# Last groups' MLP layers: reordered tail on TensorE and ScalarE, freed lookup banks taken for layers 2 and 3, and the last pair load split over three DMA queues

A Trainium2 kernel in raw Bass, reviewed for correctness before it was run.

## The reference

~~~python
import numpy as np
import jax
import jax.numpy as jnp
def _softmax(x, axis=-1):
    return jax.nn.softmax(x, axis=axis)
def _gelu(x):
    return jax.nn.gelu(x, approximate=True)
def _silu(x):
    return jax.nn.silu(x)
def _sigmoid(x):
    return jax.nn.sigmoid(x)
def _layernorm(x, axis=-1, eps=1e-05):
    m = jnp.mean(x, axis=axis, keepdims=True)
    v = jnp.var(x, axis=axis, keepdims=True)
    return (x - m) / jnp.sqrt(v + eps)
def _scatter_add(tgt, idx, src, axis=0):
    return tgt.at[idx].add(src)
def _segment_sum(src, seg, n):
    return jax.ops.segment_sum(src, seg, n)
kernel_name = 'mk_dlrm_tower_d1_rec_r8_e22437'
def setup_inputs(seed: int=0):
    np.random.seed(seed)
    _w = jnp.asarray
    def _rec_inputs():
        import jax
        import jax.numpy as jnp
        _tk = jax.random.key(seed)
        ids = jnp.stack([jax.random.randint(jax.random.fold_in(_tk, 200 + f), (2048,), 0, v, jnp.int32) for f, v in enumerate([12500, 12500, 1250, 125000, 12500, 12500, 1250, 12500, 1000, 1000, 1000, 1000, 12500, 1250, 12500, 1000, 1000, 1000, 1000, 1000, 12500, 12500, 1250, 1000, 1000, 1000])], axis=1)
        tbl_0 = 0.05 * jax.random.normal(jax.random.fold_in(_tk, 500 + 0), (12500, 128), jnp.float32)
        tbl_1 = 0.05 * jax.random.normal(jax.random.fold_in(_tk, 500 + 1), (12500, 128), jnp.float32)
        tbl_2 = 0.05 * jax.random.normal(jax.random.fold_in(_tk, 500 + 2), (1250, 128), jnp.float32)
        tbl_3 = 0.05 * jax.random.normal(jax.random.fold_in(_tk, 500 + 3), (125000, 128), jnp.float32)
        tbl_4 = 0.05 * jax.random.normal(jax.random.fold_in(_tk, 500 + 4), (12500, 128), jnp.float32)
        tbl_5 = 0.05 * jax.random.normal(jax.random.fold_in(_tk, 500 + 5), (12500, 128), jnp.float32)
        tbl_6 = 0.05 * jax.random.normal(jax.random.fold_in(_tk, 500 + 6), (1250, 128), jnp.float32)
        tbl_7 = 0.05 * jax.random.normal(jax.random.fold_in(_tk, 500 + 7), (12500, 128), jnp.float32)
        tbl_8 = 0.05 * jax.random.normal(jax.random.fold_in(_tk, 500 + 8), (1000, 128), jnp.float32)
        tbl_9 = 0.05 * jax.random.normal(jax.random.fold_in(_tk, 500 + 9), (1000, 128), jnp.float32)
        tbl_10 = 0.05 * jax.random.normal(jax.random.fold_in(_tk, 500 + 10), (1000, 128), jnp.float32)
        tbl_11 = 0.05 * jax.random.normal(jax.random.fold_in(_tk, 500 + 11), (1000, 128), jnp.float32)
        tbl_12 = 0.05 * jax.random.normal(jax.random.fold_in(_tk, 500 + 12), (12500, 128), jnp.float32)
        tbl_13 = 0.05 * jax.random.normal(jax.random.fold_in(_tk, 500 + 13), (1250, 128), jnp.float32)
        tbl_14 = 0.05 * jax.random.normal(jax.random.fold_in(_tk, 500 + 14), (12500, 128), jnp.float32)
        tbl_15 = 0.05 * jax.random.normal(jax.random.fold_in(_tk, 500 + 15), (1000, 128), jnp.float32)
        tbl_16 = 0.05 * jax.random.normal(jax.random.fold_in(_tk, 500 + 16), (1000, 128), jnp.float32)
        tbl_17 = 0.05 * jax.random.normal(jax.random.fold_in(_tk, 500 + 17), (1000, 128), jnp.float32)
        tbl_18 = 0.05 * jax.random.normal(jax.random.fold_in(_tk, 500 + 18), (1000, 128), jnp.float32)
        tbl_19 = 0.05 * jax.random.normal(jax.random.fold_in(_tk, 500 + 19), (1000, 128), jnp.float32)
        tbl_20 = 0.05 * jax.random.normal(jax.random.fold_in(_tk, 500 + 20), (12500, 128), jnp.float32)
        tbl_21 = 0.05 * jax.random.normal(jax.random.fold_in(_tk, 500 + 21), (12500, 128), jnp.float32)
        tbl_22 = 0.05 * jax.random.normal(jax.random.fold_in(_tk, 500 + 22), (1250, 128), jnp.float32)
        tbl_23 = 0.05 * jax.random.normal(jax.random.fold_in(_tk, 500 + 23), (1000, 128), jnp.float32)
        tbl_24 = 0.05 * jax.random.normal(jax.random.fold_in(_tk, 500 + 24), (1000, 128), jnp.float32)
        tbl_25 = 0.05 * jax.random.normal(jax.random.fold_in(_tk, 500 + 25), (1000, 128), jnp.float32)
        _rk = jax.random.fold_in(_tk, 7)
        r_dense_features = -0.000520686 + 1.00062 * jax.random.normal(jax.random.fold_in(_rk, 101), (2048, 128), jnp.float32)
        W_top1 = 0.0405887 * jax.random.normal(jax.random.fold_in(_tk, 801), (607, 512), jnp.float32)
        W_top2 = 0.0441942 * jax.random.normal(jax.random.fold_in(_tk, 802), (512, 256), jnp.float32)
        W_top3 = 0.0625 * jax.random.normal(jax.random.fold_in(_tk, 803), (256, 1), jnp.float32)
        b_top1 = jnp.zeros((512,), jnp.float32)
        b_top2 = jnp.zeros((256,), jnp.float32)
        return (r_dense_features, ids, tbl_0, tbl_1, tbl_2, tbl_3, tbl_4, tbl_5, tbl_6, tbl_7, tbl_8, tbl_9, tbl_10, tbl_11, tbl_12, tbl_13, tbl_14, tbl_15, tbl_16, tbl_17, tbl_18, tbl_19, tbl_20, tbl_21, tbl_22, tbl_23, tbl_24, tbl_25, W_top1, b_top1, W_top2, b_top2, W_top3)
    r_dense_features, ids, tbl_0, tbl_1, tbl_2, tbl_3, tbl_4, tbl_5, tbl_6, tbl_7, tbl_8, tbl_9, tbl_10, tbl_11, tbl_12, tbl_13, tbl_14, tbl_15, tbl_16, tbl_17, tbl_18, tbl_19, tbl_20, tbl_21, tbl_22, tbl_23, tbl_24, tbl_25, W_top1, b_top1, W_top2, b_top2, W_top3 = _rec_inputs()
    def _L0_rec_setup():
        import jax, jax.numpy as jnp
        import numpy as np
        F = 26
        N = F + 1
        _TRIU_I, _TRIU_J = np.triu_indices(N, k=1)
        key = jax.random.key(seed)
        k1, k2 = jax.random.split(key)
        B, D = (2048, 128)
        dense_features = jax.random.normal(k1, (B, D), dtype=jnp.float32)
        sparse_features = jax.random.normal(k2, (B, F, D), dtype=jnp.float32)
        return {'dense_features': dense_features, 'sparse_features': sparse_features}
    _L0_rec_all = _L0_rec_setup()
    _L0_rec_in = {k: v for k, v in _L0_rec_all.items() if k in ()}
    del _L0_rec_all
    return {'r_dense_features': r_dense_features, 'ids': ids, 'tbl_0': tbl_0, 'tbl_1': tbl_1, 'tbl_2': tbl_2, 'tbl_3': tbl_3, 'tbl_4': tbl_4, 'tbl_5': tbl_5, 'tbl_6': tbl_6, 'tbl_7': tbl_7, 'tbl_8': tbl_8, 'tbl_9': tbl_9, 'tbl_10': tbl_10, 'tbl_11': tbl_11, 'tbl_12': tbl_12, 'tbl_13': tbl_13, 'tbl_14': tbl_14, 'tbl_15': tbl_15, 'tbl_16': tbl_16, 'tbl_17': tbl_17, 'tbl_18': tbl_18, 'tbl_19': tbl_19, 'tbl_20': tbl_20, 'tbl_21': tbl_21, 'tbl_22': tbl_22, 'tbl_23': tbl_23, 'tbl_24': tbl_24, 'tbl_25': tbl_25, 'W_top1': W_top1, 'b_top1': b_top1, 'W_top2': W_top2, 'b_top2': b_top2, 'W_top3': W_top3}
def reference(r_dense_features, ids, tbl_0, tbl_1, tbl_2, tbl_3, tbl_4, tbl_5, tbl_6, tbl_7, tbl_8, tbl_9, tbl_10, tbl_11, tbl_12, tbl_13, tbl_14, tbl_15, tbl_16, tbl_17, tbl_18, tbl_19, tbl_20, tbl_21, tbl_22, tbl_23, tbl_24, tbl_25, W_top1, b_top1, W_top2, b_top2, W_top3):
    import jax
    import jax.numpy as jnp
    def _L0_rec_ref(dense_features, sparse_features):
        import jax, jax.numpy as jnp
        import numpy as np
        F = 26
        N = F + 1
        _TRIU_I, _TRIU_J = np.triu_indices(N, k=1)
        combined = jnp.concatenate([dense_features[:, None, :], sparse_features], axis=1)
        interactions = jnp.einsum('bnd,bmd->bnm', combined, combined)
        interactions_flat = interactions[:, _TRIU_I, _TRIU_J]
        return jnp.concatenate([dense_features, interactions_flat], axis=1)
    e = jnp.stack([tbl_0[ids[:, 0]], tbl_1[ids[:, 1]], tbl_2[ids[:, 2]], tbl_3[ids[:, 3]], tbl_4[ids[:, 4]], tbl_5[ids[:, 5]], tbl_6[ids[:, 6]], tbl_7[ids[:, 7]], tbl_8[ids[:, 8]], tbl_9[ids[:, 9]], tbl_10[ids[:, 10]], tbl_11[ids[:, 11]], tbl_12[ids[:, 12]], tbl_13[ids[:, 13]], tbl_14[ids[:, 14]], tbl_15[ids[:, 15]], tbl_16[ids[:, 16]], tbl_17[ids[:, 17]], tbl_18[ids[:, 18]], tbl_19[ids[:, 19]], tbl_20[ids[:, 20]], tbl_21[ids[:, 21]], tbl_22[ids[:, 22]], tbl_23[ids[:, 23]], tbl_24[ids[:, 24]], tbl_25[ids[:, 25]]], axis=1)
    z = _L0_rec_ref(r_dense_features, e)
    z = z.reshape(z.shape[0], -1)
    h = jnp.concatenate([z, r_dense_features], axis=1)
    h = jnp.maximum(h @ W_top1 + b_top1, 0.0)
    h = jnp.maximum(h @ W_top2 + b_top2, 0.0)
    y = h @ W_top3
    return y
_drawn_inputs = setup_inputs
def setup_inputs(seed=0):
    import zlib
    import numpy as np
    out = dict(_drawn_inputs(seed))
    spreads = {'b_top1': (0.0, 0.1), 'b_top2': (0.0, 0.1)}
    factors = {}
    for name, (base, spread) in spreads.items():
        noise = np.random.default_rng([zlib.crc32(name.encode()), seed]).standard_normal(out[name].shape)
        drawn = base * np.exp(spread * noise) if base else spread * noise
        out[name] = jnp.asarray(drawn.astype(out[name].dtype))
    for name, factor in factors.items():
        out[name] = (out[name] * factor).astype(out[name].dtype)
    return out
~~~

## The kernel before

This version passed the check below.

~~~python
import numpy as np
import concourse.bass as bass
from concourse import mybir
from contextlib import ExitStack
P = 128
D = 128
TABLES = 26
FEATURES = TABLES + 1
LOOKED = [8, 9, 10, 11, 15, 16, 17, 18, 19, 23]
GATHERED = [k for k in range(TABLES) if k not in LOOKED]
ORDER = [0] + [1 + k for k in LOOKED] + [1 + k for k in GATHERED]
LOOKS = len(LOOKED)
LOOK_PAIRS = LOOKS // 2
ID_SLOTS = 5
AHEAD = 6
FIRST_GATHERED = 1 + LOOKS
PARTS = 8
UNIT_OF = 4
UNITS = len(GATHERED) // UNIT_OF
N = 256
TILES = N // P
TURNS = TILES * UNITS
ROW = 32
QUADS = P // ROW
IN_QUAD = N // QUADS
STEPS = 4
IN_STEP = IN_QUAD // STEPS
BLOCK = P // QUADS
RAWS = 3
SPREAD = 112
SHIFTS = (FEATURES - 1) // 2
CHUNK_I = 9
CHUNKS = FEATURES // CHUNK_I
CHUNK_ROWS = CHUNK_I * SHIFTS
WIDTH = FEATURES + SHIFTS
BANK = 512
H1 = 512
H2 = 256
L1 = H1 // P
L2 = H2 // P
def build(nc, dense_t, index_t, look_rows_t, tables, w1_dense, w1_pairs, b1, w2, b2, w3, y):
    fp32, fp32r, int32, int16 = mybir.dt.float32, mybir.dt.float32r, mybir.dt.int32, mybir.dt.int16
    ALU = mybir.AluOpType
    ACT = mybir.ActivationFunctionType
    batch = dense_t.shape[1]
    groups = batch // N
    table_rows = tables[LOOKED[0]].shape[0] // PARTS
    assert batch % N == 0 and all(tables[k].shape[0] == table_rows * PARTS for k in LOOKED)
    assert SPREAD < table_rows <= P and LOOKS % 2 == 0 and len(GATHERED) % UNIT_OF == 0 and FEATURES <= ROW
    assert TURNS == 8 and STEPS == 4 and LOOKS == 10 and AHEAD == 6 and groups > 3
    ctx = ExitStack()
    with ctx:
        def sbuf(name, shape, dt=fp32):
            return ctx.enter_context(nc.sbuf_tensor(name, shape, dt))
        def psum(name, shape):
            return ctx.enter_context(nc.psum_tensor(name, shape, fp32))
        def sem(name):
            return ctx.enter_context(nc.semaphore(name))
        table_high = sbuf("table_high", [P, LOOKS, PARTS, D], fp32r)
        table_low = sbuf("table_low", [P, LOOKS, PARTS, D], fp32r)
        match = [sbuf(f"match{b}", [P, PARTS, N], fp32r) for b in range(2)]
        look_ids = [sbuf(f"look_ids{b}", [P, 2, N], int16) for b in range(ID_SLOTS)]
        row_number = sbuf("row_number", [P, PARTS], int32)
        turned = [sbuf(f"turned{b}", [D, N * FEATURES + ROW - FEATURES]) for b in range(2)]
        rows = [sbuf(f"rows{b}", [P, len(GATHERED), D]) for b in range(2)]
        index = sbuf("index", [P, groups * TILES, len(GATHERED)], int32)
        grams = sbuf("grams", [P, FEATURES, IN_QUAD])
        pairs = sbuf("pairs", [P, 2, CHUNKS, N])
        hidden1 = sbuf("hidden1", [P, L1, N])
        hidden2 = sbuf("hidden2", [P, L2, N])
        dense = sbuf("dense", [D, batch])
        w1_dense_sum = sbuf("w1_dense_sum", [D, H1])
        w1_pairs_sb = sbuf("w1_pairs_sb", [P, CHUNKS, H1])
        w2_sb = sbuf("w2_sb", [P, L1, H2])
        w3_sb = sbuf("w3_sb", [P, L2])
        b1_sb = sbuf("b1_sb", [P, L1])
        b2_sb = sbuf("b2_sb", [P, L2])
        identity = sbuf("identity", [P, P])
        y_row = sbuf("y_row", [1, 2, N])
        raw = [place.rearrange("p a b -> p (a b)")[0:table_rows, 0:PARTS * D]
               for place in (grams[:], pairs[:].rearrange("p h c n -> p (h c) n"), hidden1[:])]
        w1_dense_second = hidden2[:].rearrange("p a b -> p (a b)")
        by_sample = [turned[b][:, 0:N * FEATURES].rearrange("d (n f) -> d n f", f=FEATURES) for b in range(2)]
        scratch = nc.dram_tensor("scratch", (QUADS, ROW, WIDTH, IN_QUAD), fp32).ap()
        look_ps = [psum(f"look_ps{b}", [P, 2, N]) for b in range(2)]
        mid_ps = [psum(f"mid_ps{b}", [P, BANK]) for b in range(3)]
        layer_banks = psum("layer_banks", [P, 2, 2, N])
        layer_ps = [layer_banks[:, b] for b in range(2)]
        raw_ps = layer_banks[:].rearrange("p b h n -> p (b h n)")[0:table_rows]
        row_number_ps = psum("row_number_ps", [P, PARTS])
        first_index_in = sem("first_index_in")
        index_in = sem("index_in")
        look_ids_in = [sem(f"look_ids_in{b}") for b in range(ID_SLOTS)]
        raw_in = [sem(f"raw_in{b}") for b in range(RAWS)]
        dense_in = [sem(f"dense_in{g}") for g in range(groups)]
        w1_dense_in = sem("w1_dense_in")
        weights_in = sem("weights_in")
        gathered = [[sem(f"gathered{b}_{u}") for u in range(UNITS)] for b in range(2)]
        zeroed = sem("zeroed")
        identity_made = sem("identity_made")
        row_numbers_made = sem("row_numbers_made")
        row_numbers_copied = sem("row_numbers_copied")
        pads_zeroed = sem("pads_zeroed")
        tables_high = sem("tables_high")
        raw_copied = sem("raw_copied")
        tables_split = sem("tables_split")
        weights_summed = sem("weights_summed")
        match_ready = sem("match_ready")
        look_done = sem("look_done")
        looked = sem("looked")
        dense_put = sem("dense_put")
        turn_done = sem("turn_done")
        gram_done = sem("gram_done")
        mid_out = sem("mid_out")
        scratch_in = sem("scratch_in")
        pairs_in = sem("pairs_in")
        last_chunk_in = sem("last_chunk_in")
        layer1_done = sem("layer1_done")
        hidden1_ready = sem("hidden1_ready")
        layer2_done = sem("layer2_done")
        hidden2_ready = sem("hidden2_ready")
        layer3_done = sem("layer3_done")
        y_copied = sem("y_copied")
        y_stored = [sem(f"y_stored{b}") for b in range(2)]
        SCRATCH_DMAS = 2 * 16
        PAIRS_DMAS = CHUNKS * QUADS * 16
        WEIGHT_DMAS = 5 * 16
        def after(eng, sem, count):
            if count > 0:
                eng.wait_ge(sem, count)
        def look_number(g, r):
            if g == 0:
                return 2 * r if r < AHEAD else AHEAD + r
            if g == 1 and r < AHEAD:
                return 2 * r + 1
            return LOOKS * g + r
        def pair_number(g, q):
            if g == 0:
                return 2 * q if q < AHEAD // 2 else AHEAD // 2 + q
            if g == 1 and q < AHEAD // 2:
                return 2 * q + 1
            return LOOK_PAIRS * g + q
        def pair_end(number):
            if number < AHEAD:
                return look_number(number % 2, number // 2 * 2 + 1) + 1
            return 2 * number + 2
        PERIOD = TURNS + STEPS
        def turn_number(g, k):
            if g == 0:
                return k
            first = TURNS + PERIOD * (g - 1)
            if k >= STEPS and g + 1 == groups:
                return first + (10, 11, 12, 13)[k - STEPS]
            return first + (2 * k + 1 if k < STEPS else k + STEPS)
        def gram_number(g, k):
            first = TURNS + PERIOD * g
            if g + 1 == groups:
                return first - PERIOD + (8, 9, 14, 15)[k]
            return first + 2 * k
        block = ctx.enter_context(nc.Block())
        def load_pairs(eng, g, c, signal):
            for s in range(QUADS):
                first = s * ROW * WIDTH + c * CHUNK_I * (WIDTH + 1) + 1
                skewed = bass.AP(scratch.tensor, first * IN_QUAD,
                                 [[(WIDTH + 1) * IN_QUAD, CHUNK_I], [IN_QUAD, SHIFTS], [1, IN_QUAD]])
                eng.dma_start(pairs[0:CHUNK_ROWS, g % 2, c, s * IN_QUAD:(s + 1) * IN_QUAD], skewed).then_inc(signal, 16)
        @block.sync
        def _(sp):
            def load_look_ids(g, q):
                number = pair_number(g, q)
                b = number % ID_SLOTS
                if number >= ID_SLOTS:
                    sp.wait_ge(match_ready, pair_end(number - ID_SLOTS))
                sp.dma_start(look_ids[b][:].rearrange("p r n -> p (r n)"),
                             look_rows_t[number:number + 1, :].broadcast_to([P, 2 * N])).then_inc(look_ids_in[b], 16)
            def load_raw(r):
                b = r % RAWS
                rows_of = tables[LOOKED[r]].rearrange("(p c) d -> p (c d)", c=PARTS)
                after(sp, tables_split, r - RAWS + 1)
                sp.dma_start(raw[b][0:SPREAD], rows_of[0:SPREAD]).then_inc(raw_in[b], 16)
                sp.dma_start(raw[b][SPREAD:table_rows], rows_of[SPREAD:table_rows]).then_inc(raw_in[b], 16)
            def load_dense(g):
                sp.dma_start(dense[:, g * N:(g + 1) * N], dense_t[:, g * N:(g + 1) * N]).then_inc(dense_in[g], 16)
            def repack(g):
                sp.wait_ge(mid_out, gram_number(g, STEPS - 1) + 1)
                after(sp, pairs_in, PAIRS_DMAS * g)
                flat = scratch.rearrange("s i j x -> (s i) j x")
                sp.dma_start(flat[:, 0:FEATURES], grams[:]).then_inc(scratch_in, 16)
                sp.dma_start(flat[:, FEATURES:WIDTH], grams[:, 0:SHIFTS]).then_inc(scratch_in, 16)
                sp.wait_ge(scratch_in, SCRATCH_DMAS * (g + 1))
                after(sp, layer1_done, 2 * (g - 1))
                for c in range(CHUNKS if g + 1 < groups else CHUNKS - 1):
                    load_pairs(sp, g, c, pairs_in)
            def store_y(g):
                sp.wait_ge(y_copied, g + 1)
                sp.dma_start(y[:, g * N:(g + 1) * N], y_row[:, g % 2, :]).then_inc(y_stored[g % 2], 16)
            sp.dma_start(index[:, 0], index_t[:, 0:len(GATHERED)]).then_inc(first_index_in, 16)
            load_raw(0)
            load_look_ids(0, 0)
            load_look_ids(1, 0)
            load_raw(1)
            load_raw(2)
            load_look_ids(0, 1)
            load_look_ids(1, 1)
            load_look_ids(0, 2)
            load_raw(3)
            load_raw(4)
            load_look_ids(1, 2)
            load_look_ids(0, 3)
            load_raw(5)
            load_raw(6)
            load_look_ids(0, 4)
            load_raw(7)
            load_look_ids(1, 3)
            load_raw(8)
            load_look_ids(1, 4)
            load_raw(9)
            load_dense(0)
            sp.wait_ge(gram_done, 1)
            load_dense(1)
            load_look_ids(2, 0)
            sp.wait_ge(look_done, look_number(1, 6) + 1)
            sp.dma_start(w1_dense_sum[:], w1_dense[:, 0, :]).then_inc(w1_dense_in, 16)
            load_look_ids(2, 1)
            sp.wait_ge(look_done, look_number(1, 7) + 1)
            sp.dma_start(w1_dense_second, w1_dense[:, 1, :]).then_inc(w1_dense_in, 16)
            load_look_ids(2, 2)
            sp.wait_ge(look_done, look_number(1, 8) + 1)
            sp.dma_start(w1_pairs_sb[0:CHUNK_ROWS], w1_pairs).then_inc(weights_in, 16)
            sp.dma_start(b1_sb[:], b1).then_inc(weights_in, 16)
            sp.wait_ge(look_done, look_number(1, 9) + 1)
            sp.dma_start(w2_sb[:], w2).then_inc(weights_in, 16)
            sp.dma_start(b2_sb[:], b2).then_inc(weights_in, 16)
            sp.dma_start(w3_sb[:], w3).then_inc(weights_in, 16)
            for g in range(1, groups):
                if g + 1 < groups:
                    load_dense(g + 1)
                    load_look_ids(g + 1, 3)
                repack(g - 1)
                if g + 1 < groups:
                    load_look_ids(g + 1, 4)
                if g >= 2 and g + 1 < groups:
                    store_y(g - 2)
                if g + 2 < groups:
                    for q in range(AHEAD // 2):
                        load_look_ids(g + 2, q)
            repack(groups - 1)
            store_y(groups - 3)
            store_y(groups - 2)
            store_y(groups - 1)
            for b in range(2):
                sp.wait_ge(y_stored[b], 16 * (groups // 2))
        @block.gpsimd
        def _(pool):
            nc.gpsimd.iota(row_number[:], pattern=[[1, PARTS]], base=0,
                           channel_multiplier=PARTS).then_inc(row_numbers_made, 1)
            nc.gpsimd.memset(identity[:], 0.0).then_inc(zeroed, 1)
            pool.wait_ge(zeroed, 1)
            nc.gpsimd.affine_select(out=identity[:], in_=identity[:], compare_op=ALU.not_equal, fill=1.0,
                                    base=0, pattern=[[-1, P]], channel_multiplier=1).then_inc(identity_made, 1)
            pool.wait_ge(first_index_in, 16)
            for j in range(groups * TILES):
                if j == 1:
                    pool.wait_ge(index_in, 16)
                for u in range(UNITS):
                    after(pool, turn_done, UNITS * (j - 2) + u + 1)
                    for n in range(UNIT_OF):
                        at = u * UNIT_OF + n
                        pool.indirect_dma_start(
                            out=rows[j % 2][:, at, :], out_offset=None, in_=tables[GATHERED[at]],
                            in_offset=bass.IndirectOffsetOnAxis(ap=index[:, j, at:at + 1], axis=0),
                        ).then_inc(gathered[j % 2][u], 16)
            pool.wait_ge(scratch_in, SCRATCH_DMAS * groups)
            pool.wait_ge(layer1_done, 2 * (groups - 2))
            load_pairs(pool, groups - 1, CHUNKS - 1, last_chunk_in)
        @block.tensor
        def _(pe):
            def look(g, r):
                number, pair = look_number(g, r), pair_number(g, r // 2)
                if g == 0:
                    pe.wait_ge(tables_split, r + 1)
                after(pe, looked, pair - 1)
                pe.wait_ge(match_ready, number + 1)
                for c in range(PARTS):
                    for part in (table_high, table_low):
                        last = nc.tensor.matmul(look_ps[pair % 2][:, r % 2, :], part[0:table_rows, r, c, :],
                                                match[number % 2][0:table_rows, c, :],
                                                start=(c == 0 and part is table_high),
                                                stop=(c == PARTS - 1 and part is table_low))
                last.then_inc(look_done, 1)
            def turn(g, k):
                j, u = g * TILES + k // UNITS, k % UNITS
                number = turn_number(g, k)
                after(pe, mid_out, number - 2)
                pe.wait_ge(gathered[j % 2][u], 16 * UNIT_OF * (j // 2 + 1))
                for n in range(UNIT_OF):
                    last = nc.tensor.transpose(mid_ps[number % 3][:, n * P:(n + 1) * P],
                                               rows[j % 2][:, u * UNIT_OF + n, :], identity[:])
                last.then_inc(turn_done, 1)
            def gram(g, k):
                number = gram_number(g, k)
                if k == 0:
                    pe.wait_ge(mid_out, turn_number(g, TURNS - 1 if g + 1 < groups else UNITS - 1) + 1)
                    pe.wait_ge(looked, pair_number(g, LOOK_PAIRS - 1) + 1)
                    pe.wait_ge(dense_put, g + 1)
                if k == STEPS // TILES and g + 1 == groups:
                    pe.wait_ge(mid_out, turn_number(g, TURNS - 1) + 1)
                after(pe, mid_out, number - 2)
                for i in range(IN_STEP):
                    for s in range(QUADS):
                        x = k * IN_STEP + i
                        n = (x // BLOCK * P + s * BLOCK + x % BLOCK) * FEATURES
                        last = nc.tensor.matmul(
                            mid_ps[number % 3][s * ROW:(s + 1) * ROW, i * FEATURES:(i + 1) * FEATURES],
                            turned[g % 2][:, n:n + ROW], turned[g % 2][:, n:n + FEATURES], start=True, stop=True)
                last.then_inc(gram_done, 1)
            def layer1(g, o):
                if o == 0 and g + 1 < groups:
                    pe.wait_ge(pairs_in, PAIRS_DMAS * (g + 1))
                if o == 0 and g + 1 == groups:
                    pe.wait_ge(pairs_in, PAIRS_DMAS * (g + 1) - QUADS * 16)
                    pe.wait_ge(last_chunk_in, QUADS * 16)
                if o == 2:
                    after(pe, y_copied, g)
                if o == 0:
                    pe.wait_ge(dense_in[g], 16)
                nc.tensor.matmul(layer_ps[o // 2][:, o % 2, :], w1_dense_sum[:, o * P:(o + 1) * P],
                                 dense[:, g * N:(g + 1) * N], start=True, stop=False)
                for c in range(CHUNKS):
                    last = nc.tensor.matmul(layer_ps[o // 2][:, o % 2, :], w1_pairs_sb[0:CHUNK_ROWS, c, o * P:(o + 1) * P],
                                            pairs[0:CHUNK_ROWS, g % 2, c, :], start=False, stop=(c == CHUNKS - 1))
                if o % 2 == 1:
                    last.then_inc(layer1_done, 1)
            def layer2(g):
                pe.wait_ge(hidden1_ready, L1 * (g + 1))
                for o in range(L2):
                    for c in range(L1):
                        last = nc.tensor.matmul(layer_ps[0][:, o, :], w2_sb[:, c, o * P:(o + 1) * P], hidden1[:, c, :],
                                                start=(c == 0), stop=(c == L1 - 1))
                last.then_inc(layer2_done, 1)
            def layer3(g):
                pe.wait_ge(hidden2_ready, L2 * (g + 1))
                for c in range(L2):
                    last = nc.tensor.matmul(layer_ps[1][0:1, 0, :], w3_sb[:, c:c + 1], hidden2[:, c, :],
                                            start=(c == 0), stop=(c == L2 - 1))
                last.then_inc(layer3_done, 1)
            pe.wait_ge(identity_made, 1)
            pe.wait_ge(pads_zeroed, 2)
            for r in range(AHEAD):
                look(0, r)
                look(1, r)
                if r > 0:
                    turn(0, r - 1)
            look(0, 6)
            turn(0, 5)
            look(0, 7)
            turn(0, 6)
            look(0, 8)
            turn(0, 7)
            look(0, 9)
            for g in range(1, groups - 1):
                if g == 2:
                    pe.wait_ge(weights_summed, 1)
                    pe.wait_ge(weights_in, WEIGHT_DMAS)
                gram(g - 1, 0)
                turn(g, 0)
                look(g, 6)
                if g >= 2:
                    layer1(g - 2, 0)
                    layer1(g - 2, 1)
                gram(g - 1, 1)
                turn(g, 1)
                look(g, 7)
                if g >= 2:
                    layer1(g - 2, 2)
                    layer1(g - 2, 3)
                gram(g - 1, 2)
                turn(g, 2)
                look(g, 8)
                if g >= 2:
                    layer2(g - 2)
                gram(g - 1, 3)
                turn(g, 3)
                look(g, 9)
                if g >= 2:
                    layer3(g - 2)
                turn(g, 4)
                look(g + 1, 0)
                look(g + 1, 1)
                turn(g, 5)
                look(g + 1, 2)
                turn(g, 6)
                look(g + 1, 3)
                turn(g, 7)
                look(g + 1, 4)
                look(g + 1, 5)
            g = groups - 1
            for k in range(STEPS):
                gram(g - 1, k)
                turn(g, k)
                look(g, AHEAD + k)
            layer1(g - 2, 0)
            layer1(g - 2, 1)
            gram(g, 0)
            layer1(g - 2, 2)
            gram(g, 1)
            turn(g, 4)
            turn(g, 5)
            turn(g, 6)
            turn(g, 7)
            layer1(g - 2, 3)
            gram(g, 2)
            layer2(g - 2)
            gram(g, 3)
            layer3(g - 2)
            for g in (groups - 2, groups - 1):
                for o in range(L1):
                    layer1(g, o)
                layer2(g)
                layer3(g)
        @block.vector
        def _(dve):
            def matches(g, r):
                number, pair = look_number(g, r), pair_number(g, r // 2)
                b = pair % ID_SLOTS
                if r % 2 == 0:
                    dve.wait_ge(look_ids_in[b], 16 * (pair // ID_SLOTS + 1))
                after(dve, look_done, number - 1)
                shape = [table_rows, PARTS, N]
                nc.vector.tensor_tensor(
                    match[number % 2][0:table_rows],
                    look_ids[b][0:table_rows, r % 2].unsqueeze(1).broadcast_to(shape),
                    row_number_ps[0:table_rows].unsqueeze(2).broadcast_to(shape),
                    ALU.is_equal).then_inc(match_ready, 1)
            def split_low(r):
                dve.wait_ge(tables_high, r + 1)
                dve.wait_ge(raw_copied, r + 1)
                nc.vector.tensor_tensor(table_low[0:table_rows, r].rearrange("p c d -> p (c d)"), raw_ps,
                                        table_high[0:table_rows, r].bitcast(fp32).rearrange("p c d -> p (c d)"),
                                        ALU.subtract).then_inc(tables_split, 1)
            dve.wait_ge(row_numbers_made, 1)
            nc.vector.tensor_copy(row_number_ps[:], row_number[:]).then_inc(row_numbers_copied, 1)
            for b in range(2):
                nc.vector.memset(turned[b][:, N * FEATURES:], 0.0).then_inc(pads_zeroed, 1)
            dve.wait_ge(row_numbers_copied, 1)
            for r in range(LOOKS):
                matches(0, r)
                split_low(r)
                if r < AHEAD:
                    matches(1, r)
            for r in range(AHEAD, LOOKS):
                matches(1, r)
            dve.wait_ge(w1_dense_in, 2 * 16)
            nc.vector.tensor_tensor(w1_dense_sum[:], w1_dense_sum[:], w1_dense_second, ALU.add).then_inc(weights_summed, 1)
            for g in range(2, groups):
                for r in range(LOOKS):
                    matches(g, r)
        @block.scalar
        def _(act):
            def split_high(r):
                act.wait_ge(raw_in[r % RAWS], 2 * 16 * (r // RAWS + 1))
                nc.scalar.copy(table_high[0:table_rows, r].rearrange("p c d -> p (c d)"),
                               raw[r % RAWS]).then_inc(tables_high, 1)
            def copy_raw(r):
                after(act, tables_split, r)
                nc.scalar.copy(raw_ps, raw[r % RAWS]).then_inc(raw_copied, 1)
            def take_look(g, pair):
                number = pair_number(g, pair)
                act.wait_ge(look_done, pair_end(number))
                nc.scalar.copy(by_sample[g % 2][:, :, 1 + 2 * pair:3 + 2 * pair],
                               look_ps[number % 2][:].rearrange("d f n -> d n f")).then_inc(looked, 1)
            def take_turned(g, k):
                tile, u = k // UNITS, k % UNITS
                act.wait_ge(turn_done, TURNS * g + k + 1)
                first = FIRST_GATHERED + u * UNIT_OF
                nc.scalar.copy(by_sample[g % 2][:, tile * P:(tile + 1) * P, first:first + UNIT_OF],
                               mid_ps[turn_number(g, k) % 3][:].rearrange("d (f x) -> d x f", f=UNIT_OF)).then_inc(mid_out, 1)
            def put_dense(g):
                act.wait_ge(dense_in[g], 16)
                nc.scalar.copy(by_sample[g % 2][:, :, 0].rearrange("d (t s x) -> d s t x", t=TILES, s=QUADS),
                               dense[:, g * N:(g + 1) * N].rearrange("d (s t x) -> d s t x", t=TILES, s=QUADS)).then_inc(
                                   dense_put, 1)
            def take_gram(g, k):
                act.wait_ge(gram_done, STEPS * g + k + 1)
                if k == 0:
                    after(act, scratch_in, SCRATCH_DMAS * g)
                nc.scalar.copy(grams[:, :, k * IN_STEP:(k + 1) * IN_STEP],
                               mid_ps[gram_number(g, k) % 3][:, 0:IN_STEP * FEATURES].rearrange(
                                   "p (x j) -> p j x", j=FEATURES)).then_inc(mid_out, 1)
            def relu1(g, half):
                act.wait_ge(layer1_done, 2 * g + half + 1)
                for o in (2 * half, 2 * half + 1):
                    nc.scalar.activation(hidden1[:, o, :], layer_ps[half][:, o % 2, :], ACT.Relu,
                                         bias=b1_sb[:, o:o + 1]).then_inc(hidden1_ready, 1)
            def relu2(g):
                act.wait_ge(layer2_done, g + 1)
                for o in range(L2):
                    nc.scalar.activation(hidden2[:, o, :], layer_ps[0][:, o, :], ACT.Relu,
                                         bias=b2_sb[:, o:o + 1]).then_inc(hidden2_ready, 1)
            def copy_y(g):
                act.wait_ge(layer3_done, g + 1)
                after(act, y_stored[g % 2], 16 * (g // 2))
                nc.scalar.copy(y_row[:, g % 2, :], layer_ps[1][0:1, 0, :]).then_inc(y_copied, 1)
            nc.scalar.dma_start(index[:, 1:].rearrange("p a b -> p (a b)"),
                                index_t[:, len(GATHERED):]).then_inc(index_in, 16)
            for r in range(RAWS):
                split_high(r)
                if r == 0:
                    copy_raw(0)
            for r in range(AHEAD):
                copy_raw(r + 1)
                if r % 2 == 1:
                    take_look(0, r // 2)
                    take_look(1, r // 2)
                split_high(r + RAWS)
                if r > 0:
                    take_turned(0, r - 1)
            copy_raw(7)
            take_turned(0, 5)
            copy_raw(8)
            split_high(9)
            take_look(0, 3)
            copy_raw(9)
            take_turned(0, 6)
            take_turned(0, 7)
            take_look(0, 4)
            put_dense(0)
            act.wait_ge(tables_split, LOOKS)
            for g in range(1, groups - 1):
                if g == 2:
                    act.wait_ge(weights_summed, 1)
                    act.wait_ge(weights_in, WEIGHT_DMAS)
                take_gram(g - 1, 0)
                take_turned(g, 0)
                if g >= 2:
                    relu1(g - 2, 0)
                take_gram(g - 1, 1)
                take_turned(g, 1)
                take_look(g, 3)
                if g >= 2:
                    relu1(g - 2, 1)
                take_gram(g - 1, 2)
                take_turned(g, 2)
                if g >= 2:
                    relu2(g - 2)
                take_gram(g - 1, 3)
                take_turned(g, 3)
                take_look(g, 4)
                if g >= 2:
                    copy_y(g - 2)
                take_turned(g, 4)
                take_look(g + 1, 0)
                take_turned(g, 5)
                put_dense(g)
                take_turned(g, 6)
                take_look(g + 1, 1)
                take_turned(g, 7)
                take_look(g + 1, 2)
            g = groups - 1
            take_gram(g - 1, 0)
            take_turned(g, 0)
            take_gram(g - 1, 1)
            take_turned(g, 1)
            take_look(g, 3)
            take_gram(g - 1, 2)
            take_turned(g, 2)
            put_dense(g)
            take_gram(g - 1, 3)
            take_turned(g, 3)
            take_look(g, 4)
            relu1(g - 2, 0)
            take_gram(g, 0)
            take_gram(g, 1)
            take_turned(g, 4)
            take_turned(g, 5)
            take_turned(g, 6)
            take_turned(g, 7)
            relu1(g - 2, 1)
            take_gram(g, 2)
            relu2(g - 2)
            take_gram(g, 3)
            copy_y(g - 2)
            for g in (groups - 2, groups - 1):
                for half in range(2):
                    relu1(g, half)
                relu2(g)
                copy_y(g)
def kernel(**inputs):
    import concourse.bacc as bacc
    from concourse.bass_utils import run_bass_kernel_spmd
    a = {name: np.ascontiguousarray(value) for name, value in inputs.items()}
    w1, w2, w3 = a["W_top1"], a["W_top2"], a["W_top3"]
    batch = a["ids"].shape[0]
    groups = batch // N
    n_pairs = FEATURES * (FEATURES - 1) // 2
    w1_dense = np.stack([w1[:D], w1[D + n_pairs:]], axis=1)
    row_of = {}
    for i in range(FEATURES):
        for j in range(i + 1, FEATURES):
            row_of[i, j] = D + len(row_of)
    order = []
    for i in range(FEATURES):
        for s in range(1, SHIFTS + 1):
            one, two = ORDER[i], ORDER[(i + s) % FEATURES]
            order.append(row_of[min(one, two), max(one, two)])
    w1_pairs = w1[order].reshape(CHUNKS, CHUNK_ROWS, H1).transpose(1, 0, 2)
    index = a["ids"][:, GATHERED].reshape(batch // P, P, len(GATHERED)).transpose(1, 0, 2).reshape(P, -1)
    low_halves = np.ascontiguousarray(a["ids"]).view(np.int16).reshape(batch, TABLES, -1)[:, :, 0]
    look_rows = low_halves[:, LOOKED].reshape(groups, N, LOOK_PAIRS, 2).transpose(0, 2, 3, 1)
    opening = look_rows[0:2, 0:AHEAD // 2].transpose(1, 0, 2, 3).reshape(-1, 2 * N)
    look_rows = np.concatenate([opening, look_rows[0, AHEAD // 2:].reshape(-1, 2 * N),
                                look_rows[1, AHEAD // 2:].reshape(-1, 2 * N), look_rows[2:].reshape(-1, 2 * N)])
    dense_t = a["r_dense_features"].reshape(groups, TILES, QUADS, BLOCK, D).transpose(4, 0, 2, 1, 3).reshape(D, batch)
    arrays = {
        "dense_t": dense_t, "index": index, "look_rows": look_rows,
        **{f"table{k}": a[f"tbl_{k}"] for k in range(TABLES)},
        "w1_dense": w1_dense, "w1_pairs": w1_pairs, "b1": a["b_top1"].reshape(L1, P).T,
        "w2": w2.reshape(L1, P, H2).transpose(1, 0, 2), "b2": a["b_top2"].reshape(L2, P).T,
        "w3": w3.reshape(L2, P).T,
    }
    arrays = {name: np.ascontiguousarray(v) for name, v in arrays.items()}
    nc = bacc.Bacc("TRN2", target_bir_lowering=False, num_devices=1, dynamic_dma_scratch_size=4096)
    ap = {name: nc.dram_tensor(f"in_{name}", v.shape, mybir.dt.from_np(v.dtype), kind="ExternalInput").ap()
          for name, v in arrays.items()}
    y = nc.dram_tensor("out_y", (1, batch), mybir.dt.float32, kind="ExternalOutput").ap()
    build(nc, ap["dense_t"], ap["index"], ap["look_rows"], [ap[f"table{k}"] for k in range(TABLES)],
          ap["w1_dense"], ap["w1_pairs"], ap["b1"], ap["w2"], ap["b2"], ap["w3"], y)
    result = run_bass_kernel_spmd(nc, [{f"in_{name}": v for name, v in arrays.items()}], core_ids=[0])
    out = result.results[0]["out_y"].reshape(groups, QUADS, TILES, BLOCK)
    return np.ascontiguousarray(out.transpose(0, 2, 1, 3)).reshape(batch, 1)
~~~

## The change

The end of the kernel is a serial chain of the three MLP layers for the last groups, and this version overlaps neighbouring groups there. Once the lookups are over, `look_ps[0]` takes the layer 2 output of the last two groups and `look_ps[1]` takes the layer 3 output of the last three. Layer 1 of the next group can then use `layer_ps` without waiting for an earlier y copy. The last group's three pair chunks are loaded from the SP, ACT and Pool queues, one chunk each.

~~~diff
--- before.py
+++ after.py
@@ -113,8 +113,9 @@
         gram_done = sem("gram_done")
         mid_out = sem("mid_out")
         scratch_in = sem("scratch_in")
         pairs_in = sem("pairs_in")
+        middle_chunk_in = sem("middle_chunk_in")
         last_chunk_in = sem("last_chunk_in")
         layer1_done = sem("layer1_done")
         hidden1_ready = sem("hidden1_ready")
         layer2_done = sem("layer2_done")
@@ -156,8 +157,12 @@
             first = TURNS + PERIOD * g
             if g + 1 == groups:
                 return first - PERIOD + (8, 9, 14, 15)[k]
             return first + 2 * k
+        def layer2_ps(g):
+            return look_ps[0] if g + 2 >= groups else layer_ps[0]
+        def layer3_ps(g):
+            return (look_ps[1] if g + 3 >= groups else layer_ps[1])[0:1, 0, :]
         block = ctx.enter_context(nc.Block())
         def load_pairs(eng, g, c, signal):
             for s in range(QUADS):
                 first = s * ROW * WIDTH + c * CHUNK_I * (WIDTH + 1) + 1
@@ -188,9 +193,9 @@
                 sp.dma_start(flat[:, 0:FEATURES], grams[:]).then_inc(scratch_in, 16)
                 sp.dma_start(flat[:, FEATURES:WIDTH], grams[:, 0:SHIFTS]).then_inc(scratch_in, 16)
                 sp.wait_ge(scratch_in, SCRATCH_DMAS * (g + 1))
                 after(sp, layer1_done, 2 * (g - 1))
-                for c in range(CHUNKS if g + 1 < groups else CHUNKS - 1):
+                for c in range(CHUNKS if g + 1 < groups else 1):
                     load_pairs(sp, g, c, pairs_in)
             def store_y(g):
                 sp.wait_ge(y_copied, g + 1)
                 sp.dma_start(y[:, g * N:(g + 1) * N], y_row[:, g % 2, :]).then_inc(y_stored[g % 2], 16)
@@ -317,11 +322,12 @@
             def layer1(g, o):
                 if o == 0 and g + 1 < groups:
                     pe.wait_ge(pairs_in, PAIRS_DMAS * (g + 1))
                 if o == 0 and g + 1 == groups:
-                    pe.wait_ge(pairs_in, PAIRS_DMAS * (g + 1) - QUADS * 16)
+                    pe.wait_ge(pairs_in, PAIRS_DMAS * (g + 1) - 2 * QUADS * 16)
+                    pe.wait_ge(middle_chunk_in, QUADS * 16)
                     pe.wait_ge(last_chunk_in, QUADS * 16)
-                if o == 2:
+                if o == 2 and g + 2 < groups:
                     after(pe, y_copied, g)
                 if o == 0:
                     pe.wait_ge(dense_in[g], 16)
                 nc.tensor.matmul(layer_ps[o // 2][:, o % 2, :], w1_dense_sum[:, o * P:(o + 1) * P],
@@ -334,15 +340,17 @@
             def layer2(g):
                 pe.wait_ge(hidden1_ready, L1 * (g + 1))
                 for o in range(L2):
                     for c in range(L1):
-                        last = nc.tensor.matmul(layer_ps[0][:, o, :], w2_sb[:, c, o * P:(o + 1) * P], hidden1[:, c, :],
+                        last = nc.tensor.matmul(layer2_ps(g)[:, o, :], w2_sb[:, c, o * P:(o + 1) * P], hidden1[:, c, :],
                                                 start=(c == 0), stop=(c == L1 - 1))
                 last.then_inc(layer2_done, 1)
             def layer3(g):
                 pe.wait_ge(hidden2_ready, L2 * (g + 1))
+                if g + 2 >= groups:
+                    pe.wait_ge(y_copied, g)
                 for c in range(L2):
-                    last = nc.tensor.matmul(layer_ps[1][0:1, 0, :], w3_sb[:, c:c + 1], hidden2[:, c, :],
+                    last = nc.tensor.matmul(layer3_ps(g), w3_sb[:, c:c + 1], hidden2[:, c, :],
                                             start=(c == 0), stop=(c == L2 - 1))
                 last.then_inc(layer3_done, 1)
             pe.wait_ge(identity_made, 1)
             pe.wait_ge(pads_zeroed, 2)
@@ -411,14 +419,20 @@
             layer1(g - 2, 3)
             gram(g, 2)
             layer2(g - 2)
             gram(g, 3)
+            pe.wait_ge(hidden2_ready, L2 * (g - 1))
+            for o in range(L1):
+                layer1(g - 1, o)
             layer3(g - 2)
-            for g in (groups - 2, groups - 1):
-                for o in range(L1):
-                    layer1(g, o)
-                layer2(g)
-                layer3(g)
+            layer2(g - 1)
+            layer1(g, 0)
+            layer1(g, 1)
+            layer3(g - 1)
+            layer1(g, 2)
+            layer1(g, 3)
+            layer2(g)
+            layer3(g)
         @block.vector
         def _(dve):
             def matches(g, r):
                 number, pair = look_number(g, r), pair_number(g, r // 2)
@@ -494,14 +508,14 @@
                                          bias=b1_sb[:, o:o + 1]).then_inc(hidden1_ready, 1)
             def relu2(g):
                 act.wait_ge(layer2_done, g + 1)
                 for o in range(L2):
-                    nc.scalar.activation(hidden2[:, o, :], layer_ps[0][:, o, :], ACT.Relu,
+                    nc.scalar.activation(hidden2[:, o, :], layer2_ps(g)[:, o, :], ACT.Relu,
                                          bias=b2_sb[:, o:o + 1]).then_inc(hidden2_ready, 1)
             def copy_y(g):
                 act.wait_ge(layer3_done, g + 1)
                 after(act, y_stored[g % 2], 16 * (g // 2))
-                nc.scalar.copy(y_row[:, g % 2, :], layer_ps[1][0:1, 0, :]).then_inc(y_copied, 1)
+                nc.scalar.copy(y_row[:, g % 2, :], layer3_ps(g)).then_inc(y_copied, 1)
             nc.scalar.dma_start(index[:, 1:].rearrange("p a b -> p (a b)"),
                                 index_t[:, len(GATHERED):]).then_inc(index_in, 16)
             for r in range(RAWS):
                 split_high(r)
@@ -578,14 +592,20 @@
             relu1(g - 2, 1)
             take_gram(g, 2)
             relu2(g - 2)
             take_gram(g, 3)
+            relu1(g - 1, 0)
+            relu1(g - 1, 1)
             copy_y(g - 2)
-            for g in (groups - 2, groups - 1):
-                for half in range(2):
-                    relu1(g, half)
-                relu2(g)
-                copy_y(g)
+            act.wait_ge(scratch_in, SCRATCH_DMAS * groups)
+            act.wait_ge(layer1_done, 2 * (groups - 2))
+            load_pairs(act, groups - 1, 1, middle_chunk_in)
+            relu2(g - 1)
+            relu1(g, 0)
+            copy_y(g - 1)
+            relu1(g, 1)
+            relu2(g)
+            copy_y(g)
 def kernel(**inputs):
     import concourse.bacc as bacc
     from concourse.bass_utils import run_bass_kernel_spmd
     a = {name: np.ascontiguousarray(value) for name, value in inputs.items()}
~~~

## The check

The check is the build for the chip, then a run in the instruction-level simulator with its race detector on. The run must end, and the outputs must be finite and agree with the reference within bounds. The ways it can end:

A. it passes
B. a data race: two accesses to the same memory (SBUF, PSUM or DRAM) that nothing orders, a PSUM bank conflict among them
C. a semaphore race: a wait that different increments can meet, or an increment or clear that is not ordered with a wait and can change what the wait sees
D. deadlock or hang: instructions wait on each other for ever, whether the build finds the cycle, the simulator stops, or the run times out
E. NaN or inf turns up in an output or on the way
F. wrong values: finite, but they differ from the reference by more than the check allows
G. a read of memory that was never written or still holds another tile's data, or an access out of bounds
H. the build refuses the kernel: no space, an operand or instruction that the hardware rules do not allow, or a check of the builder such as low-precision accumulation
I. the chip stops the program with an error

## The review, before the run

With batch 2048 and N = 256, `groups` is 8. The changed tail handles groups 5, 6 and 7. `layer2_ps` switches to `look_ps[0]` for 6 and 7, and `layer3_ps` switches to `look_ps[1]` for 5, 6 and 7. Producer and consumer call the same helper, so they cannot disagree on the bank.

**Least trusted: the removed wait `if o == 2 and g + 2 < groups`.**
- Layer1(5,2) still waits for `y_copied` 5, so copy_y(4), the last y read of `layer_ps[1]`, is over.
- Layer1(6,2) overwrites what relu1(5,1) read. Layer2(5) has already waited for `hidden1_ready` 24, which covers that read.
- Layer1(7,2) overwrites what relu1(6,1) read. Layer2(6) waited for `hidden1_ready` 28 before it.

**`layer_ps[0]`.** Layer1(6,0) overwrites layer2(5)'s output, which relu2(5) reads. The new `pe.wait_ge(hidden2_ready, L2 * (g - 1))` is 12, exactly groups 0 to 5. Layer1(7,0) follows relu1(6,0) through `hidden1_ready` 28.

**`look_ps` reuse.** gram(7,0) waits for `looked` at 35 + 4 + 1 = 40, which is every take_look. It precedes layer3(5) and layer2(6) on PE.
- Within `look_ps[0]`, layer2(7) follows relu2(6) because layer3(6) waited for `hidden2_ready` 14.
- Within `look_ps[1]`, layer3(6) and layer3(7) wait for `y_copied` 6 and 7, the copies of groups 5 and 6.
- Each `look_ps` tensor is one 2 KiB bank and `layer_banks` is two, so overlapping PE writes and ACT reads fall in different banks. Each accumulation group opens with `start` after the previous one in its bank has closed.

**hidden1 and hidden2.**
- relu1(6) follows relu2(5), which waited for `layer2_done` 6. relu1(7) follows relu2(6), which waited for 7.
- relu2(6) follows copy_y(5), which waited for `layer3_done` 6, so layer3(5) has read hidden2. relu2(7) follows copy_y(6) in the same way.

**Pair load of group 7.**
- SP loads chunk 0, ACT chunk 1 and Pool chunk 2.
- `pairs_in` ends at 7·192 + 64 = 1408. The wait is 1536 − 128 = 1408. `middle_chunk_in` and `last_chunk_in` reach 64 each, and PE waits for both.
- The target `pairs[:, 1]` was last read by layer1(5). ACT waits for `layer1_done` 12 first and `scratch_in` 256, the full total. Layer1(6) reads the other half.
- repack(7) waits for `pairs_in` 1344 before it overwrites scratch.

**Deadlock.**
- PE order: layer2(5), gram(7,3), layer1(6), layer3(5), layer2(6), layer1(7,0–1), layer3(6), layer1(7,2–3), layer2(7), layer3(7).
- ACT order: relu2(5), take_gram(7,3), relu1(6), copy_y(5), the pair load, relu2(6), relu1(7,0), copy_y(6), relu1(7,1), relu2(7), copy_y(7).
- Each ACT wait names PE work already reached. PE's wait for the middle chunk needs copy_y(5), whose layer3(5) precedes layer1(7,0).
- ACT's `scratch_in` wait needs SP's repack(7). That needs take_gram(7,3), already past, and repack(6)'s loads, which need `layer1_done` 10.
- copy_y(7) needs `y_stored[1]` 48, so store_y(5). SP issues that after repack(7) and `y_copied` 6, so nothing cycles.

**Semaphore counts.** `layer1_done` goes 13, 14, 15, 16 and relu1 waits for the same values in that order. `y_copied`, `layer3_done` and `hidden2_ready` each have one incrementing engine, in group order.

**Build.**
- `look_ps[b]` and `layer_ps[b]` both have shape [P, 2, N], so the helper indexing is valid.
- ACT already issues a DMA, and the chunk access pattern is the one SP used.
- One more semaphore stays below the 256 on the core, of which some are reserved, and no memory is added.

**Numerics and layout.** The operands and the accumulation order within each output are unchanged. Groups 0 to 4 keep their old banks and waits.

Chances: A 93%, B 3%, C 1%, D 1%, E 0.3%, F 0.7%, G 0.3%, H 0.5%, I 0.2%.

Forecast: A.

## The result

The version passed the check.

## An earlier try

An earlier version of this change failed with a data race:

~~~text
PsumBankConflict: PSUM bank conflict (core 0): PE WRITE(layer_banks) and the earlier Activation READ(layer_banks) both use PSUM bank 5, partitions 0-31, and nothing orders them: the earlier instruction is Activation instruction #205 and engine PE is only synchronized with Activation instructions through #202. Two engines may not access one 2048-byte PSUM bank within the same 32-partition quadrant at the same time, reads included and whether or not their bytes overlap (here partitions 0-127 on Activation and 0-127 on PE): the bank is one single-ported RAM per partition and the hardware does not arbitrate. On trn2 the NEFF runs to completion and NRT reports TRAINIUM_NC_ERROR_TYPE_PSUM_COLLISION (NRT_EXEC_COMPLETED_WITH_ERR, code 1004), a colliding read can return corrupted data and a colliding Activation or DVE write is mostly dropped; measured for every pairing of a PE write, an Activation read or write and a DVE read or write in one block, clean across quadrants and across banks. Order the two with a semaphore wait, or put them on different banks. (neuron-cc's scheduler fences such pairs, in a pass concourse does not run; Tile serializes the accesses to each PSUM bank.)
[cut]
~~~

From that version to this one:

~~~diff
--- before.py
+++ after.py
@@ -420,6 +420,7 @@
             gram(g, 2)
             layer2(g - 2)
             gram(g, 3)
+            pe.wait_ge(hidden2_ready, L2 * (g - 1))
             for o in range(L1):
                 layer1(g - 1, o)
             layer3(g - 2)
~~~

## Which parts matter

Each of these was run through the same check:

- the change without its part at lines 321 to 338 (from `pe.wait_ge(pairs_in, PAIRS_DMAS * (g + 1) - QUADS * 16)`) of the kernel before: deadlocked ("DeadlockException: Deadlock detected! / simulate(): machine quiescent with 42 timeline(s) still parked — deadlock: /   core 0 I-319: parked on SemWait { wait: SyncWait { sync_type: semaphore, id: 153, ant_name: Some("y_copied"), wait_mode: sem_ge_imm, wait_value: Some(6), wait_reg: None }, receive_overhead_ns: 0 }")
- the change without its part at lines 503 to 587 (from `nc.scalar.copy(y_row[:, g % 2, :], layer_ps[1][0:1, 0, :]).then_inc(y_`) of the kernel before: deadlocked ("DeadlockException: Deadlock detected! / simulate(): machine quiescent with 5 timeline(s) still parked — deadlock: /   core 0 I-321: parked on SemWait { wait: SyncWait { sync_type: semaphore, id: 153, ant_name: Some("y_copied"), wait_mode: sem_ge_imm, wait_value: Some(7), wait_reg: None }, receive_overhead_ns: 0 }")

## Why

With batch 2048 and `N = 256`, `groups` is 8, so the new tail covers groups 5, 6 and 7. Declared in order, the PSUM tensors take banks 0–1 (`look_ps`), 2–4 (`mid_ps`), 5–6 (`layer_banks`) and 7 (`row_number_ps`).

**`layer_ps[0]` after group 5.** `layer2_ps(5)` is still `layer_ps[0]`, because 5 + 2 is below 8. On ACT, `relu2(5)` reads it. On PE, `layer1(6, 0)` now overwrites it, ahead of `layer3(5)`, whose wait used to stand between the two. The line that orders them is `pe.wait_ge(hidden2_ready, L2 * (g - 1))`: 2 × 6 = 12, exactly the increments of `relu2` for groups 0 to 5.

The earlier try decides this. It lacked that line alone and failed on "PSUM bank 5" between a PE write and an earlier Activation read. PE was synchronized only "through #202" while the read was "#205". That fits the code: PE's last knowledge was `hidden1_ready` 24 from `relu1(5, 1)`, and then come one `take_gram` copy and the two `relu2(5)` activations. The message names no function, so that match is a reading of the code.

**The removed y wait.** PE order is `layer1(6, 2)`, then `layer3(5)`. The old `if o == 2:` would make `layer1(6, 2)` wait for `y_copied` 6, set by `copy_y(5)`, which waits for `layer3_done` 6 from that later `layer3(5)`. So exempting group 6 is required by the new order; for group 7 the wait would name `copy_y(6)`, whose `layer3(6)` comes before `layer1(7, 2)`. It is safe because y of group 5 now leaves from `look_ps[1]`, `layer1(5, 2)` still waited for `y_copied` 5, and `layer2(5)` waited for `hidden1_ready` 24, which covers the read by `relu1(5, 1)`.

The run without lines 321 to 338 deadlocked with a waiter on `y_copied` 6. SP's `store_y(5)` waits for the same value, so the printed waiter need not be PE's. That run also put the output of `layer2` back in `layer_ps[0]`, dropped the `middle_chunk_in` wait and restored a `pairs_in` wait of 1472, which 1408 increments cannot meet. In PE order that `pairs_in` wait comes later, at `layer1(7, 0)`.

**The middle chunk.** SP loads chunk 0, ACT chunk 1, Pool chunk 2. `pairs_in` ends at 7·192 + 64 = 1408, and the wait is 1536 − 128 = 1408. `middle_chunk_in` and `last_chunk_in` each reach 64.

The run without lines 503 to 587 loses the ACT load. PE then stops at `layer1(7, 0)` on `middle_chunk_in`, before `layer3(6)`. ACT's `copy_y(6)` waits for that `layer3(6)`, so `y_copied` never reaches 7. The printed waiter on 7 must be SP's `store_y(6)`, since `layer3(7)` on PE lies beyond the stop. It is a victim, not the cause.

**The borrowed banks.** `gram(7, 0)` waits for `looked` 40, all the lookup copies, before `layer3(5)` or `layer2(6)` write there. Between groups, `layer3` waits for `y_copied` 6 and 7. By ACT's order these two waits look redundant: `hidden2_ready` 14 comes from `relu2(6)`, which follows `copy_y(5)`, and 16 follows `copy_y(6)` likewise. Dropping them was not run.

**hidden1 and hidden2.** `relu1(6)` follows `relu2(5)`, which waited for `layer2_done` 6. `relu2(6)` follows `copy_y(5)`, which waited for `layer3_done` 6. The same order also comes from PE: `relu2(6)` waits for `layer2_done` 7, and `layer2(6)` comes after `layer3(5)` there.

The runs leave out several lines at once, so neither isolates the `pairs_in` count nor the bank swap of `copy_y`. Nothing shown measures time.

## On a chip

The pass says nothing about speed on a chip. The Trainium skill's page "DMA: Bandwidth & Descriptors" states that DMAs from SP, ACT and Pool share the same 16 engines and that issuing from several saves only issue time, so what the three-way load gains there is open; no chip run is shown.

## The review in hindsight

The review was right. The deciding step was "The new `pe.wait_ge(hidden2_ready, L2 * (g - 1))` is 12, exactly groups 0 to 5", which is the very line whose absence gave the earlier try its bank conflict. The count of `pairs_in` at 1408 and the two engine orders spoke against a hang.

One gap is real but harmless. The review named the removed `o == 2` wait as least trusted and asked only whether dropping it was safe. It did not say that keeping it would stop PE, because `layer1(6, 2)` now precedes `layer3(5)`. The place that had actually failed before was `layer_ps[0]`, which it treated second and briefly.

## What to carry to other kernels

When work of the next group is hoisted above a later layer, list the waits that the moved-over code used to supply. Here the `hidden2_ready` wait inside `layer3` had been ordering a PSUM reuse, and it had to be put back by hand. Check also the waits that move along with the hoisted code, since one may now name work behind it on the same engine. When a load moves to another queue, change the count, the new semaphore and the issuing code together; the run without the issuing part hung.
